# # Second-layer rows: diagonal-block loads and products moved to the end of the row from row 4 on, the vector engine's sum reordered, and waits and unused names tidied

A Trainium2 kernel in raw Bass, reviewed for correctness before it was run.

## The reference

~~~python
import numpy as np
import jax
import jax.numpy as jnp
def _softmax(x, axis=-1):
    return jax.nn.softmax(x, axis=axis)
def _gelu(x):
    return jax.nn.gelu(x, approximate=True)
def _silu(x):
    return jax.nn.silu(x)
def _sigmoid(x):
    return jax.nn.sigmoid(x)
def _layernorm(x, axis=-1, eps=1e-05):
    m = jnp.mean(x, axis=axis, keepdims=True)
    v = jnp.var(x, axis=axis, keepdims=True)
    return (x - m) / jnp.sqrt(v + eps)
def _scatter_add(tgt, idx, src, axis=0):
    return tgt.at[idx].add(src)
def _segment_sum(src, seg, n):
    return jax.ops.segment_sum(src, seg, n)
kernel_name = 'mk_adj_preln_d2_adj_r2_d24bcc'
def setup_inputs(seed: int=0):
    np.random.seed(seed)
    _w = jnp.asarray
    def _rec_inputs():
        import jax
        import jax.numpy as jnp
        _gk = jax.random.key(seed)
        x = -0.000929 + 1 * jax.random.normal(jax.random.fold_in(_gk, 1), (8192, 64), jnp.float32)
        _a = jax.random.bernoulli(jax.random.fold_in(_gk, 2), 0.000976562, (8192, 8192))
        _a = jnp.logical_or(_a, jnp.eye(8192, dtype=bool))
        _af = _a.astype(jnp.float32)
        _af = _af * jax.random.uniform(jax.random.fold_in(_gk, 3), (8192, 8192), jnp.float32, 0.05, 1)
        adj = _af
        return (x, adj)
    x, adj = _rec_inputs()
    def _L0_gnn_setup():
        import jax, jax.numpy as jnp
        import numpy as np
        P_DROP = 0.1
        key = jax.random.key(seed)
        k1, k2, k3 = jax.random.split(key, 3)
        N, D = (8192, 64)
        x = jax.random.normal(k1, (N, D), dtype=jnp.float32)
        adj = jax.random.uniform(k2, (N, N), dtype=jnp.float32)
        u = jax.random.uniform(k3, (N, D), dtype=jnp.float32)
        return {'x': x, 'adj': adj, 'u': u}
    _L0_gnn_all = _L0_gnn_setup()
    _L0_gnn_in = {k: v for k, v in _L0_gnn_all.items() if k in ('u',)}
    del _L0_gnn_all
    def _L1_gnn_setup():
        import jax, jax.numpy as jnp
        import numpy as np
        HOP = 2
        N = 8192
        HIDDEN = 64
        key = jax.random.key(seed)
        k1, k2, k3 = jax.random.split(key, 3)
        user_embs = jax.random.normal(k1, (N, HIDDEN), dtype=jnp.float32)
        adj = jax.random.uniform(k2, (N, N), dtype=jnp.float32)
        limit = float(np.sqrt(6.0 / (2 * HIDDEN + HIDDEN)))
        W = jax.random.uniform(k3, (HOP, 2 * HIDDEN, HIDDEN), dtype=jnp.float32, minval=-limit, maxval=limit)
        return {'user_embs': user_embs, 'adj': adj, 'W': W}
    _L1_gnn_all = _L1_gnn_setup()
    _L1_gnn_in = {k: v for k, v in _L1_gnn_all.items() if k in ('W',)}
    del _L1_gnn_all
    return {'x': x, 'adj': adj, 'L0_gnn_u': _L0_gnn_in['u'], 'L1_gnn_W': _L1_gnn_in['W']}
def reference(x, adj, L0_gnn_u, L1_gnn_W):
    import jax
    import jax.numpy as jnp
    def _L0_gnn_ref(x, adj, u):
        import jax, jax.numpy as jnp
        import numpy as np
        P_DROP = 0.1
        keep = (u >= P_DROP).astype(x.dtype)
        x_drop = x * keep / (1.0 - P_DROP)
        return jnp.matmul(adj, x_drop)
    def _L1_gnn_ref(user_embs, adj, W):
        import jax, jax.numpy as jnp
        import numpy as np
        HOP = 2
        N = 8192
        HIDDEN = 64
        x = user_embs
        for k in range(HOP):
            agg = adj @ x
            x = jnp.tanh(jnp.concatenate([agg, x], axis=1) @ W[k])
        return x
    h = jnp.maximum(_layernorm(x, axis=-1), 0.0)
    x = x + _L0_gnn_ref(h, adj, L0_gnn_u)
    h = jnp.maximum(_layernorm(x, axis=-1), 0.0)
    x = x + _L1_gnn_ref(h, adj, L1_gnn_W)
    return x
_drawn_inputs = setup_inputs
def setup_inputs(seed=0):
    import zlib
    import numpy as np
    out = dict(_drawn_inputs(seed))
    spreads = {}
    factors = {}
    for name, (base, spread) in spreads.items():
        noise = np.random.default_rng([zlib.crc32(name.encode()), seed]).standard_normal(out[name].shape)
        drawn = base * np.exp(spread * noise) if base else spread * noise
        out[name] = jnp.asarray(drawn.astype(out[name].dtype))
    for name, factor in factors.items():
        out[name] = (out[name] * factor).astype(out[name].dtype)
    return out
~~~

## The kernel before

This version passed the check below.

Parts that the change does not touch are left out, as marked.

~~~python
from contextlib import ExitStack
import numpy as np
import concourse.bass as bass
from concourse import mybir
N, D = 8192, 64
P = 128
BLK = 512
NB = N // BLK
Q = BLK // P
KT = N // P
SLOTS = 8
USES = NB // SLOTS
ITEMS = SLOTS // 2
SETS = range(1, NB // ITEMS)
SHORT = range(1, ITEMS + 1)
KEPT = {s: NB - 1 if s < 2 else s for s in (0, 1, *range(NB - ITEMS, NB))}
LATE = (NB - 3, NB - 2)
CUE = {a: ITEMS * a if a else 2 for a in (0, *SETS)}
AHEAD = (1, 2, 3)
PIECES = [1, 3, 4, 4, 4]
EPS = 1e-5
P_DROP = 0.1
F32 = mybir.dt.float32
BF16 = mybir.dt.bfloat16
ALU = mybir.AluOpType
ACT = mybir.ActivationFunctionType
AX = mybir.AxisListType
def rows_in(a):
    return ITEMS if a < SETS[-1] else ITEMS - 1
def fours_before(a):
# ... lines 31 to 44 left out
SHORT_BLOCKS = 1 + max(x[3] for t in SHORT for x in short_row(t))
SHORT_UNDER = 1 + max(x[4] for t in SHORT for x in short_row(t) if x[0])
# ... lines 47 to 57 left out
B_BLOCKS = SHORT_BLOCKS + SLOTS * fours_before(SETS[-1] + 1)
B_UNDER = SHORT_UNDER + ITEMS * fours_before(SETS[-1] + 1)
def diag_buffer(t):
    return 2 + t if t < 2 else t % 2
def row_at(r):
# ... lines 63 to 65 left out
def gnn_program(nc, adj, x, u, w, eye, out):
    with ExitStack() as ctx:
        def sb(name, shape, dt=F32):
            return ctx.enter_context(nc.sbuf_tensor(name, shape, dt))
        def bank(name, shape):
            return ctx.enter_context(nc.psum_tensor(name, shape, F32))
        def sem(name):
            return ctx.enter_context(nc.semaphore(name))
        ring = sb("ring", [P, SLOTS, Q * BLK])
        diag = sb("diag", [P, 4, Q * BLK])
        spare = sb("spare", [P, 2, Q * BLK])
        early = [spare[:, 1, :], spare[:, 0, :], diag[:, 2, :], diag[:, 3, :]]
        H = sb("H", [P, KT, 2 * D])
        X = sb("X", [P, KT, D])
        part = sb("part", [P, NB, BLK])
        per = BLK // D
        U_ = part[:, 0:KT // per, :].rearrange("p i (t d) -> p (i t) d", d=D)
        scratch = part[:, KT // per:KT // per + 2, :].rearrange("p i (t d) -> p (i t) d", d=D)
        cat2 = sb("cat2", [P, 2, BLK])
        cat = cat2[:, 0, :]
        fus = sb("fus", [P, BLK])
        low = first = sb("low", [P, BLK])
        hs = sb("hs", [P, Q, D])
        h2s = sb("h2s", [P, Q, D])
        xs = sb("xs", [P, Q, D])
        col = sb("col", [P, Q, D])
        xc = col
        ident = sb("ident", [P, P])
        eye2 = sb("eye2", [P, D])
        ws = sb("ws", [P, 2, D])
        zeros = sb("zeros", [P, BLK], BF16)
        epsb = sb("epsb", [P, 1])
        st = sb("st", [P, 6, KT])
        psU = bank("psU", [P, BLK])
# ... lines 100 to 105 left out
        slot_full = [sem(f"slot_full{k}") for k in range(SLOTS)]
        slot_free = [sem(f"slot_free{k}") for k in range(SLOTS)]
        diag_first = [sem(f"diag_first{t}") for t in range(ITEMS)]
        early_full = [sem(f"early_full{k}") for k in range(len(early))]
        diag_full, consts = sem("diag_full"), sem("consts")
        x_in = [sem(f"x_in{k}") for k in range(len(PIECES))]
        u_in = [sem(f"u_in{k}") for k in range(len(PIECES))]
        h0_ready, pre_var, pre_std = sem("h0_ready"), sem("pre_var"), sem("pre_std")
        zero_ready = sem("zero_ready")
        dchain, settled = sem("dchain"), sem("settled")
        a_v_done, a_v_out = sem("a_v_done"), sem("a_v_out")
        a_done, a_u_out, a_f_out, a_part, a_xp = [sem(n) for n in ("a_done", "a_u_out", "a_f_out", "a_part", "a_xp")]
        a_var, a_std, a_x1, a_h1 = sem("a_var"), sem("a_std"), sem("a_x1"), sem("a_h1")
        b_ahead = sem("b_ahead")
        b_hs, b_d1, b_T, b_hT, b_low, b_done, b_up, b_cat, b_fout = [sem(n) for n in (
            "b_hs", "b_d1", "b_T", "b_hT", "b_low", "b_done", "b_up", "b_cat", "b_fout")]
        b_z, b_h2s, b_h2, b_d3, b_d3out = [sem(n) for n in ("b_z", "b_h2s", "b_h2", "b_d3", "b_d3out")]
        b_col, b_under, b_added = sem("b_col"), sem("b_under"), sem("b_added")
        e_hs, e_T, e_hT, e_mm, e_sum, e_low, e_cat, e_z, e_th, e_o, e_out, e_last = [sem(n) for n in (
            "e_hs", "e_T", "e_hT", "e_mm", "e_sum", "e_low", "e_cat", "e_z", "e_th", "e_o", "e_out", "e_last")]
        block = ctx.enter_context(nc.Block())
        def settle(eng):
            eng.sem_inc(settled, 1)
        def slot(s):
            return ring[:, s % SLOTS, :]
        def bank_d1(t):
            return {1: psV, 2: psU}[t] if isinstance(t, int) and t in (1, 2) else psD1
        def kept(s):
# ... lines 134 to 136 left out
        def among(eng, b, a, least, then, otherwise):
# ... lines 138 to 141 left out
            else:
                with eng.If(b > least - 1):
                    then()
                with eng.Else():
                    otherwise()
        def slot_use(place, a=None, b=None):
            use = USES * NB + place // SLOTS
            return place % SLOTS, use if a is None else use + (a + 1) * b
        def number_of(number, a=None, b=None):
            return number if a is None else number + ITEMS * (a + 1) * b
        @block.sync
        def _(sp):
            last = 0
            for k, blocks in enumerate(PIECES):
# ... lines 156 to 158 left out
                for s in range(last, min(last + blocks, SLOTS)):
                    sp.dma_start(slot(s), adj[s]).then_inc(slot_full[s], 16)
                last += blocks
            for s in range(SLOTS, NB):
                sp.wait_ge(slot_free[s % SLOTS], s // SLOTS)
                sp.dma_start(slot(s), adj[s]).then_inc(slot_full[s % SLOTS], 16)
            with sp.Fori(1, NB) as i:
                for s in range(NB):
                    sp.wait_ge(slot_free[s % SLOTS], USES * i + s // SLOTS)
                    if s in KEPT:
                        settle(sp)
                        with sp.If(i == KEPT[s]):
                            sp.dma_start(kept(s), adj[KEPT[s] * NB + s]).then_inc(kept_full(s), 16)
                            sp.sem_inc(slot_full[s % SLOTS], 16)
                        with sp.Else():
                            sp.dma_start(slot(s), adj[i * NB + s]).then_inc(slot_full[s % SLOTS], 16)
                    else:
                        sp.dma_start(slot(s), adj[i * NB + s]).then_inc(slot_full[s % SLOTS], 16)
            def load(k, use, block):
                sp.wait_ge(slot_free[k], use)
                settle(sp)
                sp.dma_start(ring[:, k, :], block()).then_inc(slot_full[k], 16)
            def skip(k):
                sp.sem_inc(slot_free[k], 1)
            for t in SHORT:
                for is_under, s, _, place, _ in short_row(t):
                    if t == ITEMS and (is_under, s) == (False, CUE[0]):
                        sp.wait_ge(b_d3, t)
                        sp.dma_start(diag[:, diag_buffer(t), :], adj[(NB + 1) * (NB - 1 - t)]).then_inc(diag_full, 16)
                    m, use = slot_use(place)
                    block_at = NB * (NB - 1 - s) + NB + 1 - t if is_under else NB * (NB - 1 - t) + NB - 1 - s
                    sp.wait_ge(slot_free[m], use)
                    sp.dma_start(ring[:, m, :], adj[block_at]).then_inc(slot_full[m], 16)
            for k in (2, 3):
                sp.dma_start(early[k], adj[NB * (NB - 1 - k // 2) + 1 - k % 2]).then_inc(early_full[k], 16)
            for a in SETS:
                with sp.Fori(0, rows_in(a)) as b:
                    for is_under, s, least, place, _ in long_row(a):
                        if (is_under, s) == (False, CUE[a]):
                            sp.wait_ge(b_d3, ITEMS * a + 1 + b)
                            settle(sp)
                            where = NB * NB - 1 - (NB + 1) * (ITEMS * a + 1) - (NB + 1) * b
                            with sp.If(b % 2 == 0):
                                sp.dma_start(diag[:, 1, :], adj[where]).then_inc(diag_full, 16)
                            with sp.Else():
                                sp.dma_start(diag[:, 0, :], adj[where]).then_inc(diag_full, 16)
                        m, use = slot_use(place, a, b)
                        among(sp, b, a, least,
                              lambda: load(m, use, lambda: adj[
                                  NB * (NB - 1 - s) + NB - ITEMS * a - b if is_under else
                                  NB * NB - 1 - s - NB * (ITEMS * a + 1) - NB * b]),
                              lambda: skip(m))
            def load_tail(r, j, c, row):
                m, use = slot_use(B_BLOCKS + 2 * (r - 2) + j)
                load(m, use + c, lambda: adj[NB * row + 1 - j])
            with sp.Fori(0, 3) as c:
                for k in range(2, 2 + ITEMS):
                    for j in range(2):
                        load_tail(k, j, c, NB - 1 - k - ITEMS * c)
            m, use = slot_use(B_BLOCKS + 24)
            sp.wait_ge(slot_free[m], use)
            sp.dma_start(ring[:, m, :], adj[NB]).then_inc(slot_full[m], 16)
            for r in (14, 15):
                sp.wait_ge(e_o, r + 2)
                sp.dma_start(out[row_at(r)], X[:, tiles_at(r), :]
                             .rearrange("p q d -> p (q d)")).then_inc(e_last, 16)
            sp.wait_ge(e_last, 32)
        @block.tensor
        def _(pe):
            def open_bank(ps):
                nc.tensor.matmul(ps[:, :], zeros[:, 0:P], zeros[:, :], start=True, stop=False, skip_group_check=True)
            def one(ps, moving, h, start=False):
                for q in range(Q):
                    lo = D * (q % 2)
                    m = nc.tensor.matmul(ps[lo:lo + D, :], h(q), moving[:, q * BLK:(q + 1) * BLK],
                                         start=start and q < 2, stop=q >= Q - 2, skip_group_check=True)
                return m
            def two(ps, moving, h, start=False):
                for q in range(Q):
                    m = nc.tensor.matmul(ps[:, :], h(q), moving[:, q * BLK:(q + 1) * BLK],
                                         start=start and q == 0, stop=q == Q - 1, skip_group_check=True)
                return m
            def left(j):
                return lambda q: H[:, Q * j + q, 0:D]
            def both(j):
# ... lines 244 to 259 left out
            def row_a(i, first):
# ... lines 261 to 264 left out
                else:
# ... lines 266 to 269 left out
                    pe.wait_ge(slot_full[0], 16 * USES * i + 16)
                    pe.wait_ge(a_h1, 1)
                    pe.wait_ge(a_v_out, i)
                    with pe.If(i == KEPT[0]):
                        pe.wait_ge(kept_full(0), 16)
                        two(psV, kept(0), both(0), start=True).then_inc(slot_free[0], 1)
                    with pe.Else():
                        two(psV, slot(0), both(0), start=True).then_inc(slot_free[0], 1)
                    with pe.If(i > 1):
                        pe.wait_ge(a_u_out, 2 * i)
                        settle(pe)
                        first_layer_rows()
                    pe.wait_ge(a_u_out, 2 * i)
                    pe.wait_ge(a_f_out, i + 1)
                    open_bank(psU)
                    with pe.If(i < 2):
                        open_bank(psF)
                nc.tensor.matmul(psV[:, 0:1], zeros[:, 0:P], zeros[:, 0:1], start=False, stop=True,
                                 skip_group_check=True).then_inc(a_v_done, 1)
                for s in range(0 if first else 1, NB):
                    if first:
                        pe.wait_ge(h0_ready, 1 + sum(s >= sum(PIECES[:k + 1]) for k in range(len(PIECES))))
                        pe.wait_ge(slot_full[s % SLOTS], 16 * (s // SLOTS + 1))
                        m = one(psU, slot(s), left(s))
                        m.then_inc(slot_free[s % SLOTS], 1)
                        continue
                    pe.wait_ge(slot_full[s % SLOTS], 16 * (USES * i + s // SLOTS + 1))
                    def single():
                        one(psU, slot(s), left(s)).then_inc(slot_free[s % SLOTS], 1)
                    def single_kept():
                        pe.wait_ge(kept_full(s), 16)
                        one(psU, kept(s), left(s)).then_inc(slot_free[s % SLOTS], 1)
                    def fused():
                        pe.wait_ge(a_h1, s + 1)
                        two(psF, slot(s), both(s), start=s == 1).then_inc(slot_free[s % SLOTS], 1)
                    def fused_kept():
                        pe.wait_ge(kept_full(s), 16)
                        two(psF, kept(s), both(s), start=s == 1).then_inc(slot_free[s % SLOTS], 1)
                    def single_late():
                        one(psU, slot(s), left(s))
                    with pe.If(i < s + 1):
                        if KEPT.get(s) == s:
                            with pe.If(i == s):
                                single_kept()
                            with pe.Else():
                                single()
                        else:
                            single()
                    with pe.Else():
# ... lines 319 to 330 left out
                nc.tensor.matmul(psU[:, 0:1], zeros[:, 0:P], zeros[:, 0:1], start=False, stop=True,
                                 skip_group_check=True).then_inc(a_done, 1)
            row_a(0, True)
            pe.wait_ge(consts, 16 * 5)
# ... lines 335 to 338 left out
            def ahead(t):
                pe.wait_ge(diag_first[t], 16)
                pe.wait_ge(a_h1, NB - t)
                one(bank_d1(t), diag[:, diag_buffer(t), :], right_half(NB - 1 - t), start=True).then_inc(b_ahead, 1)
            pe.wait_ge(a_v_out, NB)
            ahead(1)
            pe.wait_ge(a_u_out, 2 * NB)
            first_layer_rows()
            for s in LATE:
                pe.wait_ge(a_h1, s + 1)
                one(psD1, slot(s), right_half(s), start=s == LATE[0]).then_inc(slot_free[s % SLOTS], 1)
            ahead(2)
            fixed = lambda h: lambda q: h[:, q, :]
            def row_b(t, a=None, b=None):
                pe.wait_ge(b_fout, t + 1)
                if a is None and t == 0:
                    open_bank(psF)
                pe.wait_ge(b_hs, t + 1)
                settle(pe)
                transposes(hs).then_inc(b_T, 1)
                rows = long_row(a) if a else short_row(t) if t else ()
                seen = False
                def diagonal(ps, h, back, there, start=True):
                    if a is None:
                        one(ps, diag[:, diag_buffer(t - back), :], fixed(h), start=start).then_inc(there, 1)
                    else:
                        with pe.If(b % 2 == 0):
                            one(ps, diag[:, 1 - back, :], fixed(h), start=True).then_inc(there, 1)
                        with pe.Else():
                            one(ps, diag[:, back, :], fixed(h), start=True).then_inc(there, 1)
                for is_under, s, least, place, number in rows:
                    if (a or t == ITEMS) and (is_under, s) == (False, CUE[a or 0]):
                        pe.wait_ge(diag_full, 16 * (t - ITEMS) + 16)
                        if a:
                            settle(pe)
                        diagonal(psD1, hs, 0, b_d1)
                    m, use = slot_use(place, a, b)
                    full = 16 * use + 16
                    def right():
                        pe.wait_ge(slot_full[m], full)
                        pe.wait_ge(b_h2, s + 2)
                        two(psF, ring[:, m, :], both(NB - 1 - s), start=s == 0).then_inc(slot_free[m], 1)
                    def below():
                        if not seen:
                            pe.wait_ge(b_col, t - 2)
                        pe.wait_ge(slot_full[m], full)
                        pe.wait_ge(b_added, nth + 1)
                        ps = (psU, psV)[number % 2]
                        one(ps, ring[:, m, :], fixed(col), start=True).then_inc(slot_free[m], 1)
                        nc.tensor.matmul(ps[:, 0:1], zeros[:, 0:P], zeros[:, 0:1], start=False, stop=True,
                                         skip_group_check=True).then_inc(b_under, 1)
                    def none_below():
                        pe.wait_ge(b_added, nth + 2)
                        pe.sem_inc(b_under, 1)
                        pass_slot()
                    def pass_slot():
                        pe.sem_inc(slot_full[m], 16)
                    if is_under:
                        nth = number_of(number, a, b)
                        among(pe, b, a, least, below, none_below)
                        seen = seen or least == 0
                    else:
                        among(pe, b, a, least, right, pass_slot)
                nc.tensor.matmul(psF[:, 0:1], zeros[:, 0:P], zeros[:, 0:1], start=False, stop=True,
                                 skip_group_check=True).then_inc(b_done, 1)
                if not a and t == 0:
                    pe.wait_ge(diag_first[0], 16)
                    diagonal(psD1, hs, 0, b_d1, start=False)
                    pe.sem_inc(b_d3, 1)
                else:
                    if not a and t in AHEAD:
                        pe.sem_inc(b_d1, 1)
                    pe.wait_ge(b_d3out, t)
                    pe.wait_ge(b_h2, t + 1)
                    if a:
                        settle(pe)
                    diagonal(psD3, h2s, 1, b_d3)
                pe.wait_ge(b_cat, t + 1)
                pe.wait_ge(b_hT, t + 1)
                weights(0).then_inc(b_z, 1)
                if a is None and t == 0:
                    ahead(3)
            for t in (0, *SHORT):
                row_b(t)
            for a in SETS:
                with pe.Fori(0, rows_in(a)) as b:
                    row_b(b + ITEMS * a + 1, a, b)
            def row_tail(r, k, c):
                ps = (psU, psV)[k % 2]
                for j in range(2):
# ... lines 429 to 437 left out
                    else:
                        pe.wait_ge(b_h2, NB + 1)
                    for q in range(Q):
                        lo = D * (q % 2)
# ... lines 442 to 445 left out
                nc.tensor.matmul(ps[:, 0:1], zeros[:, 0:P], zeros[:, 0:1], start=False, stop=True,
                                 skip_group_check=True).then_inc(e_mm, 1)
            def turn_tail(r):
                pe.wait_ge(e_hT, r + 1)
                pe.wait_ge(e_hs, r + 1)
                settle(pe)
                transposes(hs).then_inc(e_T, 1)
            def out_tail(r, k):
                pe.wait_ge(e_cat, r + 1)
# ... lines 455 to 460 left out
            turn_tail(0)
            pe.wait_ge(b_d3out, NB)
            one(psD3, diag[:, (NB - 1) % 2, :], fixed(h2s), start=True).then_inc(b_d3, 1)
            row_tail(1, 1, 0)
            turn_tail(1)
# ... lines 466 to 474 left out
            pe.wait_ge(e_sum, 14 + 2)
            one(psV, ring[:, m, :], left(0), start=True).then_inc(slot_free[m], 1)
            nc.tensor.matmul(psV[:, 0:1], zeros[:, 0:P], zeros[:, 0:1], start=False, stop=True,
                             skip_group_check=True).then_inc(e_mm, 1)
            turn_tail(14)
            out_tail(13, 1)
# ... lines 481 to 484 left out
        def _(act):
            act.dma_start(ident[:, :], eye).then_inc(consts, 16)
            act.dma_start(eye2[0:D, :], eye[0:D, 0:D]).then_inc(consts, 16)
            act.dma_start(eye2[D:P, :], eye[0:D, 0:D]).then_inc(consts, 16)
            act.dma_start(ws[0:D, :, :], w[:, D:2 * D, :].rearrange("k r c -> r k c")).then_inc(consts, 16)
            act.dma_start(ws[D:P, :, :], w[:, 0:D, :].rearrange("k r c -> r k c")).then_inc(consts, 16)
            last = 0
            for k, blocks in enumerate(PIECES):
                lo, hi = Q * last, Q * (last + blocks)
                last += blocks
                act.wait_ge(pre_var, k + 1)
                nc.scalar.activation(st[:, 2, lo:hi], st[:, 1, lo:hi],
                                     ACT.Sqrt, bias=epsb[:, 0:1], scale=1.0 / D).then_inc(pre_std, 1)
            with act.Fori(0, NB) as i:
                act.wait_ge(a_done, i + 1)
                nc.scalar.activation(cat[D:P, :], psU[D:P, :], ACT.Copy).then_inc(a_u_out, 1)
                act.wait_ge(a_var, i + 1)
                nc.scalar.activation(st[:, 2, 0:Q], st[:, 1, 0:Q], ACT.Sqrt, bias=epsb[:, 0:1],
                                     scale=1.0 / D).then_inc(a_std, 1)
            act.wait_ge(a_xp, NB)
            def row_b(t):
                act.wait_ge(b_T, t + 1)
                nc.scalar.activation(cat[0:D, :], psT[:, :], ACT.Copy).then_inc(b_hT, 1)
                if isinstance(t, int) and t in AHEAD:
                    act.wait_ge(b_ahead, t)
                    act.wait_ge(b_cat, t)
                else:
                    act.wait_ge(b_d1, t + 1)
                    if not isinstance(t, int):
                        act.wait_ge(b_cat, t)
                nc.scalar.activation(low[D:P, :], bank_d1(t)[0:D, :], ACT.Copy).then_inc(b_low, 1)
                act.wait_ge(b_h2, t + 1)
                act.wait_ge(b_d3, t + 1)
                act.wait_ge(b_z, t + 1)
                nc.scalar.activation(h2s[:, :, :], psZ[:, :].rearrange("p (q d) -> p q d", d=D),
                                     ACT.Tanh).then_inc(b_h2s, 1)
            for t in (0, *AHEAD):
                row_b(t)
            with act.Fori(AHEAD[-1] + 1, NB) as t:
                row_b(t)
            def turn_tail(r, k):
                act.wait_ge(e_T, r + 2)
                nc.scalar.activation(cat2[0:D, k % 2, :], psT[:, :], ACT.Copy).then_inc(e_hT, 1)
            def low_tail(r):
                act.wait_ge(e_sum, r + 3)
                nc.scalar.activation(low[D:P, :], fus[0:D, :], ACT.Copy).then_inc(e_low, 1)
            def out_tail(r):
                act.wait_ge(e_o, r + 1)
                act.wait_ge(e_z, r + 1)
                nc.scalar.activation(xs[:, :, :], psZ[:, :].rearrange("p (q d) -> p q d", d=D),
                                     ACT.Tanh).then_inc(e_th, 1)
# ... lines 536 to 547 left out
            out_tail(12)
            act.wait_ge(b_d3out, NB + 1)
            act.wait_ge(e_cat, 14)
            nc.scalar.activation(low[D:P, :], part[0:D, 0, :], ACT.Copy).then_inc(e_low, 1)
            turn_tail(14, 0)
            out_tail(13)
            act.wait_ge(e_sum, 14 + 3)
            nc.scalar.activation(low[D:P, :], fus[0:D, :], ACT.Copy).then_inc(e_low, 1)
            turn_tail(15, 1)
            out_tail(14)
            out_tail(15)
        @block.vector
        def _(dve):
# ... lines 561 to 565 left out
            def norm(xin, xc, sq_, n, k0, base, var_sem, var_value, std_sem, h_out):
# ... lines 567 to 571 left out
                link(nc.vector.tensor_tensor(sq_, xc, xc, ALU.mult), base)
                nc.vector.tensor_reduce(var, sq_, AX.X, ALU.add).then_inc(var_sem, 1)
                dve.wait_ge(std_sem, var_value)
                link(nc.vector.reciprocal(r, std), base)
# ... lines 576 to 599 left out
            with dve.Fori(0, NB) as i:
# ... lines 601 to 603 left out
                dve.wait_ge(a_f_out, i + 1)
                nc.vector.tensor_copy(first[:, :], psV[:, :]).then_inc(a_v_out, 1)
                dve.wait_ge(a_done, i + 1)
                dve.wait_ge(a_part, i + 1)
                dve.wait_ge(a_v_out, i + 1)
                nc.vector.tensor_tensor(fus[:, :], psF[:, :], first[:, :], ALU.add).then_inc(a_f_out, 1)
                dve.wait_ge(a_f_out, i + 2)
                nc.vector.tensor_tensor(cat[0:D, :], psU[0:D, :], fus[0:D, :], ALU.add).then_inc(a_u_out, 1)
                dve.wait_ge(a_xp, i + 1)
                rows = X[:, bass.ds(Q * i, Q), :]
# ... lines 614 to 616 left out
                settle(dve)
                nc.vector.tensor_copy(rows, xs[:, :, :]).then_inc(a_h1, 1)
                assert count[0] == per_row
            base0 += per_row * NB
            dve.wait_ge(a_h1, NB)
            dve.wait_ge(a_part, NB + 1)
            dve.sem_inc(b_fout, 1)
            dve.sem_inc(b_h2, 1)
            dve.sem_inc(b_added, 2)
            high = cat[D:P, :].unsqueeze(1)
            def turn_sum(t):
                own = bass.ds(NB - 1 - t, 1)
                done = t + 1
                if isinstance(t, int) and t == 0:
                    dve.wait_ge(b_done, done)
                    nc.vector.tensor_tensor(high, psF[D:P, :].unsqueeze(1), part[D:P, own, :], ALU.add).then_inc(b_up, 1)
                    nc.vector.tensor_copy(part[0:D, own, :], psF[0:D, :].unsqueeze(1)).then_inc(b_fout, 1)
                    dve.wait_ge(b_d1, 1)
                    dve.wait_ge(b_up, 1)
                    nc.vector.tensor_tensor(high, psD1[D:P, :].unsqueeze(1), high, ALU.add).then_inc(b_up, 1)
                    dve.wait_ge(b_up, 2)
                    dve.wait_ge(b_low, 1)
                    nc.vector.tensor_tensor(high, low[D:P, :].unsqueeze(1), high, ALU.add).then_inc(b_cat, 1)
                    return
                dve.wait_ge(b_z, t)
                if isinstance(t, int) and t in AHEAD:
                    dve.wait_ge(b_ahead, t)
                else:
                    dve.wait_ge(b_d1, t + 1)
                settle(dve)
                nc.vector.tensor_tensor(high, bank_d1(t)[D:P, :].unsqueeze(1), part[D:P, own, :], ALU.add).then_inc(b_up, 1)
                dve.wait_ge(b_up, 2 * t + 1)
                dve.wait_ge(b_low, t + 1)
                settle(dve)
                nc.vector.tensor_tensor(high, low[D:P, :].unsqueeze(1), high, ALU.add).then_inc(b_up, 1)
                dve.wait_ge(b_up, 2 * t + 2)
                dve.wait_ge(b_done, done)
                settle(dve)
                nc.vector.tensor_tensor(high, psF[D:P, :].unsqueeze(1), high, ALU.add).then_inc(b_cat, 1)
                nc.vector.tensor_copy(part[0:D, own, :], psF[0:D, :].unsqueeze(1)).then_inc(b_fout, 1)
            def end_row_b(t):
                turn_sum(t)
                if isinstance(t, int) and t == 0:
                    dve.sem_inc(b_d3out, 1)
                else:
                    dve.wait_ge(b_d3, t + 1)
                    dve.wait_ge(b_fout, t + 1)
                    settle(dve)
                    before = bass.ds(NB - t, 1)
                    lo = part[0:D, before, :]
                    nc.vector.tensor_tensor(lo, psD3[0:D, :].unsqueeze(1), lo, ALU.add)
                    nc.vector.tensor_copy(part[D:P, before, :], psD3[D:P, :].unsqueeze(1)).then_inc(b_d3out, 1)
                dve.wait_ge(b_h2s, t + 1)
                settle(dve)
                nc.vector.tensor_copy(H[:, bass.ds(Q * (NB - 1) - Q * t, Q), 0:D], h2s[:, :, :]).then_inc(b_h2, 1)
            def sums(t, a=None, b=None):
                for is_under, s, least, _, number in long_row(a) if a else short_row(t):
                    if not is_under:
                        continue
                    nth = number_of(number, a, b)
                    def add():
                        dve.wait_ge(b_under, nth + 1)
                        dve.wait_ge(b_added, nth + 1)
                        nc.vector.tensor_tensor(part[:, NB - 1 - s, :], (psU, psV)[number % 2][:, :],
                                                part[:, NB - 1 - s, :], ALU.add).then_inc(b_added, 1)
                    def no_add():
                        dve.wait_ge(b_under, nth + 1)
# ... lines 684 to 697 left out
            def sum_tail(r, k):
# ... lines 699 to 702 left out
                nc.vector.tensor_tensor(fus[:, :].unsqueeze(1), (psU, psV)[k % 2][:, :].unsqueeze(1),
                                        part[:, bass.ds(NB - 1 - r, 1), :], ALU.add).then_inc(e_sum, 1)
                dve.wait_ge(e_sum, r + 3)
                dve.wait_ge(e_low, r + 1)
                nc.vector.tensor_tensor(cat2[D:P, k % 2, :], fus[D:P, :], low[D:P, :], ALU.add).then_inc(e_cat, 1)
            def out_tail(r):
                dve.wait_ge(e_th, r + 2)
                settle(dve)
                rows = X[:, tiles_at(r), :]
                nc.vector.tensor_tensor(rows, xs[:, :, :], rows, ALU.add).then_inc(e_o, 1)
            sum_tail(0, 0)
            dve.wait_ge(b_d3, NB + 1)
            nc.vector.tensor_tensor(part[0:D, 0, :], psD3[0:D, :], part[0:D, 0, :], ALU.add)
            nc.vector.tensor_copy(part[D:P, 0, :], psD3[D:P, :]).then_inc(b_d3out, 1)
            with dve.Fori(0, 6) as c:
                for k in range(1, 3):
# ... lines 719 to 722 left out
            out_tail(12)
            dve.wait_ge(b_d3out, NB + 1)
            dve.wait_ge(e_z, 13)
            dve.wait_ge(e_low, 15)
            nc.vector.tensor_tensor(cat2[D:P, 0, :], part[D:P, 0, :], low[D:P, :], ALU.add).then_inc(e_cat, 1)
            out_tail(13)
            dve.wait_ge(e_cat, 15)
            dve.wait_ge(e_mm, 15)
            nc.vector.tensor_tensor(fus[:, :], psV[:, :], part[:, 1, :], ALU.add).then_inc(e_sum, 1)
            dve.wait_ge(e_sum, 14 + 3)
            dve.wait_ge(e_low, NB)
            nc.vector.tensor_tensor(cat2[D:P, 1, :], fus[D:P, :], low[D:P, :], ALU.add).then_inc(e_cat, 1)
            out_tail(14)
            out_tail(15)
        @block.gpsimd
        def _(pool):
            pool.sem_inc(a_part, 1)
            with pool.Fori(0, NB) as i:
                pool.wait_ge(a_f_out, i + 2)
                settle(pool)
                nc.gpsimd.tensor_copy(part[D:P, bass.ds(i, 1), :], fus[D:P, :].unsqueeze(1)).then_inc(a_part, 1)
            pool.wait_ge(a_part, NB + 1)
            pool.wait_ge(a_h1, NB)
            nc.gpsimd.tensor_copy(hs[:, :, :], H[:, Q * (NB - 1):, D:2 * D]).then_inc(b_hs, 1)
            def row_b(t, seen):
                pool.wait_ge(b_T, t)
                pool.wait_ge(b_d1, t)
                settle(pool)
                nc.gpsimd.tensor_copy(hs[:, :, :], H[:, bass.ds(Q * (NB - 1) - Q * t, Q), D:2 * D]).then_inc(b_hs, 1)
                if seen is None:
                    return
                if not isinstance(seen, int) or seen > 0:
                    pool.wait_ge(b_under, seen)
                pool.wait_ge(b_h2, t)
                settle(pool)
                nc.gpsimd.tensor_copy(col[:, :, :], H[:, bass.ds(Q * (NB + 1) - Q * t, Q), 0:D]).then_inc(b_col, 1)
# ... lines 759 to 763 left out
            def h2_of(r):
                pool.wait_ge(e_T, r + 1)
                settle(pool)
                nc.gpsimd.tensor_copy(hs[:, :, :], H[:, tiles_at(r), 0:D]).then_inc(e_hs, 1)
            def store(r):
                pool.wait_ge(e_o, r + 2)
                settle(pool)
                pool.dma_start(out[row_at(r)], X[:, tiles_at(r), :]
                               .rearrange("p q d -> p (q d)")).then_inc(e_out, 16)
            pool.wait_ge(b_d1, NB)
            nc.gpsimd.tensor_copy(hs[:, :, :], H[:, Q * (NB - 1):, 0:D]).then_inc(e_hs, 1)
            pool.wait_ge(b_h2, NB + 1)
# ... lines 776 to 783 left out
def kernel(x, adj, L0_gnn_u, L1_gnn_W):
# ... lines 785 to 797 left out
    ins = {k: nc.dram_tensor(f"{k}_dram", a.shape, F32, kind="ExternalInput").ap() for k, a in arrays.items()}
    out = nc.dram_tensor("out_dram", (NB, P, Q * D), F32, kind="ExternalOutput").ap()
# ... lines 800 to 804 left out
~~~

## The change

The change simplifies the second-layer row code. From row 4 on, each diagonal adjacency block is now loaded after the row's other blocks and multiplied after the row's `psF` group closes, so the mid-row `CUE` table and the `diagonal` helper go away. Row 0, row 4 and the looped rows share one summing order on the vector engine: `psF` first, then `psD1`, then the shifted half in `low`. Rows 1 to 3 keep their products computed ahead; two implied waits are dropped, an explicit one is added in `fused_kept`, and unused names are removed.

~~~diff
--- before.py
+++ after.py
@@ -14,9 +14,8 @@
 SETS = range(1, NB // ITEMS)
 SHORT = range(1, ITEMS + 1)
 KEPT = {s: NB - 1 if s < 2 else s for s in (0, 1, *range(NB - ITEMS, NB))}
 LATE = (NB - 3, NB - 2)
-CUE = {a: ITEMS * a if a else 2 for a in (0, *SETS)}
 AHEAD = (1, 2, 3)
 PIECES = [1, 3, 4, 4, 4]
 EPS = 1e-5
 P_DROP = 0.1
@@ -83,9 +82,10 @@
         scratch = part[:, KT // per:KT // per + 2, :].rearrange("p i (t d) -> p (i t) d", d=D)
         cat2 = sb("cat2", [P, 2, BLK])
         cat = cat2[:, 0, :]
         fus = sb("fus", [P, BLK])
-        low = first = sb("low", [P, BLK])
+        low = sb("low", [P, BLK])
+        first = low
         hs = sb("hs", [P, Q, D])
         h2s = sb("h2s", [P, Q, D])
         xs = sb("xs", [P, Q, D])
         col = sb("col", [P, Q, D])
@@ -114,9 +114,9 @@
         zero_ready = sem("zero_ready")
         dchain, settled = sem("dchain"), sem("settled")
         a_v_done, a_v_out = sem("a_v_done"), sem("a_v_out")
         a_done, a_u_out, a_f_out, a_part, a_xp = [sem(n) for n in ("a_done", "a_u_out", "a_f_out", "a_part", "a_xp")]
-        a_var, a_std, a_x1, a_h1 = sem("a_var"), sem("a_std"), sem("a_x1"), sem("a_h1")
+        a_var, a_std, a_h1 = sem("a_var"), sem("a_std"), sem("a_h1")
         b_ahead = sem("b_ahead")
         b_hs, b_d1, b_T, b_hT, b_low, b_done, b_up, b_cat, b_fout = [sem(n) for n in (
             "b_hs", "b_d1", "b_T", "b_hT", "b_low", "b_done", "b_up", "b_cat", "b_fout")]
         b_z, b_h2s, b_h2, b_d3, b_d3out = [sem(n) for n in ("b_z", "b_h2s", "b_h2", "b_d3", "b_d3out")]
@@ -181,34 +181,33 @@
             def skip(k):
                 sp.sem_inc(slot_free[k], 1)
             for t in SHORT:
                 for is_under, s, _, place, _ in short_row(t):
-                    if t == ITEMS and (is_under, s) == (False, CUE[0]):
-                        sp.wait_ge(b_d3, t)
-                        sp.dma_start(diag[:, diag_buffer(t), :], adj[(NB + 1) * (NB - 1 - t)]).then_inc(diag_full, 16)
                     m, use = slot_use(place)
                     block_at = NB * (NB - 1 - s) + NB + 1 - t if is_under else NB * (NB - 1 - t) + NB - 1 - s
                     sp.wait_ge(slot_free[m], use)
                     sp.dma_start(ring[:, m, :], adj[block_at]).then_inc(slot_full[m], 16)
+                if t >= ITEMS:
+                    sp.wait_ge(b_d3, t)
+                    sp.dma_start(diag[:, diag_buffer(t), :], adj[(NB + 1) * (NB - 1 - t)]).then_inc(diag_full, 16)
             for k in (2, 3):
                 sp.dma_start(early[k], adj[NB * (NB - 1 - k // 2) + 1 - k % 2]).then_inc(early_full[k], 16)
             for a in SETS:
                 with sp.Fori(0, rows_in(a)) as b:
                     for is_under, s, least, place, _ in long_row(a):
-                        if (is_under, s) == (False, CUE[a]):
-                            sp.wait_ge(b_d3, ITEMS * a + 1 + b)
-                            settle(sp)
-                            where = NB * NB - 1 - (NB + 1) * (ITEMS * a + 1) - (NB + 1) * b
-                            with sp.If(b % 2 == 0):
-                                sp.dma_start(diag[:, 1, :], adj[where]).then_inc(diag_full, 16)
-                            with sp.Else():
-                                sp.dma_start(diag[:, 0, :], adj[where]).then_inc(diag_full, 16)
                         m, use = slot_use(place, a, b)
                         among(sp, b, a, least,
                               lambda: load(m, use, lambda: adj[
                                   NB * (NB - 1 - s) + NB - ITEMS * a - b if is_under else
                                   NB * NB - 1 - s - NB * (ITEMS * a + 1) - NB * b]),
                               lambda: skip(m))
+                    sp.wait_ge(b_d3, ITEMS * a + 1 + b)
+                    settle(sp)
+                    where = NB * NB - 1 - (NB + 1) * (ITEMS * a + 1) - (NB + 1) * b
+                    with sp.If(b % 2 == 0):
+                        sp.dma_start(diag[:, 1, :], adj[where]).then_inc(diag_full, 16)
+                    with sp.Else():
+                        sp.dma_start(diag[:, 0, :], adj[where]).then_inc(diag_full, 16)
             def load_tail(r, j, c, row):
                 m, use = slot_use(B_BLOCKS + 2 * (r - 2) + j)
                 load(m, use + c, lambda: adj[NB * row + 1 - j])
             with sp.Fori(0, 3) as c:
@@ -221,9 +220,9 @@
             for r in (14, 15):
                 sp.wait_ge(e_o, r + 2)
                 sp.dma_start(out[row_at(r)], X[:, tiles_at(r), :]
                              .rearrange("p q d -> p (q d)")).then_inc(e_last, 16)
-            sp.wait_ge(e_last, 32)
+            sp.wait_ge(e_last, 16 * 2)
         @block.tensor
         def _(pe):
             def open_bank(ps):
                 nc.tensor.matmul(ps[:, :], zeros[:, 0:P], zeros[:, :], start=True, stop=False, skip_group_check=True)
@@ -289,10 +288,9 @@
                 for s in range(0 if first else 1, NB):
                     if first:
                         pe.wait_ge(h0_ready, 1 + sum(s >= sum(PIECES[:k + 1]) for k in range(len(PIECES))))
                         pe.wait_ge(slot_full[s % SLOTS], 16 * (s // SLOTS + 1))
-                        m = one(psU, slot(s), left(s))
-                        m.then_inc(slot_free[s % SLOTS], 1)
+                        one(psU, slot(s), left(s)).then_inc(slot_free[s % SLOTS], 1)
                         continue
                     pe.wait_ge(slot_full[s % SLOTS], 16 * (USES * i + s // SLOTS + 1))
                     def single():
                         one(psU, slot(s), left(s)).then_inc(slot_free[s % SLOTS], 1)
@@ -302,8 +300,9 @@
                     def fused():
                         pe.wait_ge(a_h1, s + 1)
                         two(psF, slot(s), both(s), start=s == 1).then_inc(slot_free[s % SLOTS], 1)
                     def fused_kept():
+                        pe.wait_ge(a_h1, s + 1)
                         pe.wait_ge(kept_full(s), 16)
                         two(psF, kept(s), both(s), start=s == 1).then_inc(slot_free[s % SLOTS], 1)
                     def single_late():
                         one(psU, slot(s), left(s))
@@ -357,22 +356,9 @@
                 settle(pe)
                 transposes(hs).then_inc(b_T, 1)
                 rows = long_row(a) if a else short_row(t) if t else ()
                 seen = False
-                def diagonal(ps, h, back, there, start=True):
-                    if a is None:
-                        one(ps, diag[:, diag_buffer(t - back), :], fixed(h), start=start).then_inc(there, 1)
-                    else:
-                        with pe.If(b % 2 == 0):
-                            one(ps, diag[:, 1 - back, :], fixed(h), start=True).then_inc(there, 1)
-                        with pe.Else():
-                            one(ps, diag[:, back, :], fixed(h), start=True).then_inc(there, 1)
                 for is_under, s, least, place, number in rows:
-                    if (a or t == ITEMS) and (is_under, s) == (False, CUE[a or 0]):
-                        pe.wait_ge(diag_full, 16 * (t - ITEMS) + 16)
-                        if a:
-                            settle(pe)
-                        diagonal(psD1, hs, 0, b_d1)
                     m, use = slot_use(place, a, b)
                     full = 16 * use + 16
                     def right():
                         pe.wait_ge(slot_full[m], full)
@@ -400,20 +386,32 @@
                     else:
                         among(pe, b, a, least, right, pass_slot)
                 nc.tensor.matmul(psF[:, 0:1], zeros[:, 0:P], zeros[:, 0:1], start=False, stop=True,
                                  skip_group_check=True).then_inc(b_done, 1)
-                if not a and t == 0:
-                    pe.wait_ge(diag_first[0], 16)
-                    diagonal(psD1, hs, 0, b_d1, start=False)
-                    pe.sem_inc(b_d3, 1)
+                if a is None and t < ITEMS:
+                    pe.wait_ge(diag_first[t], 16)
                 else:
-                    if not a and t in AHEAD:
+                    pe.wait_ge(diag_full, 16 * (t - ITEMS) + 16)
+                if a is None:
+                    if t in AHEAD:
                         pe.sem_inc(b_d1, 1)
-                    pe.wait_ge(b_d3out, t)
-                    pe.wait_ge(b_h2, t + 1)
-                    if a:
-                        settle(pe)
-                    diagonal(psD3, h2s, 1, b_d3)
+                    else:
+                        one(psD1, diag[:, diag_buffer(t), :], fixed(hs), start=t > 0).then_inc(b_d1, 1)
+                    if t == 0:
+                        pe.sem_inc(b_d3, 1)
+                    else:
+                        pe.wait_ge(b_d3out, t)
+                        pe.wait_ge(b_h2, t + 1)
+                        one(psD3, diag[:, diag_buffer(t - 1), :], fixed(h2s), start=True).then_inc(b_d3, 1)
+                else:
+                    for last, (ps, h, there) in enumerate(((psD1, hs, b_d1), (psD3, h2s, b_d3))):
+                        if last:
+                            pe.wait_ge(b_d3out, t)
+                            pe.wait_ge(b_h2, t + 1)
+                        with pe.If(b % 2 == 0):
+                            one(ps, diag[:, 1 - last, :], fixed(h), start=True).then_inc(there, 1)
+                        with pe.Else():
+                            one(ps, diag[:, last, :], fixed(h), start=True).then_inc(there, 1)
                 pe.wait_ge(b_cat, t + 1)
                 pe.wait_ge(b_hT, t + 1)
                 weights(0).then_inc(b_z, 1)
                 if a is None and t == 0:
@@ -509,10 +507,8 @@
                     act.wait_ge(b_ahead, t)
                     act.wait_ge(b_cat, t)
                 else:
                     act.wait_ge(b_d1, t + 1)
-                    if not isinstance(t, int):
-                        act.wait_ge(b_cat, t)
                 nc.scalar.activation(low[D:P, :], bank_d1(t)[0:D, :], ACT.Copy).then_inc(b_low, 1)
                 act.wait_ge(b_h2, t + 1)
                 act.wait_ge(b_d3, t + 1)
                 act.wait_ge(b_z, t + 1)
@@ -625,36 +621,31 @@
             dve.sem_inc(b_added, 2)
             high = cat[D:P, :].unsqueeze(1)
             def turn_sum(t):
                 own = bass.ds(NB - 1 - t, 1)
-                done = t + 1
-                if isinstance(t, int) and t == 0:
-                    dve.wait_ge(b_done, done)
-                    nc.vector.tensor_tensor(high, psF[D:P, :].unsqueeze(1), part[D:P, own, :], ALU.add).then_inc(b_up, 1)
+                if isinstance(t, int) and t in AHEAD:
+                    part1 = part[D:P, own, :]
+                    dve.wait_ge(b_z, t)
+                    dve.wait_ge(b_ahead, t)
+                    nc.vector.tensor_tensor(high, bank_d1(t)[D:P, :].unsqueeze(1), part1, ALU.add).then_inc(b_up, 1)
+                    dve.wait_ge(b_up, 2 * t + 1)
+                    dve.wait_ge(b_low, t + 1)
+                    nc.vector.tensor_tensor(high, low[D:P, :].unsqueeze(1), high, ALU.add).then_inc(b_up, 1)
+                    dve.wait_ge(b_up, 2 * t + 2)
+                    dve.wait_ge(b_done, t + 1)
+                    nc.vector.tensor_tensor(high, psF[D:P, :].unsqueeze(1), high, ALU.add).then_inc(b_cat, 1)
                     nc.vector.tensor_copy(part[0:D, own, :], psF[0:D, :].unsqueeze(1)).then_inc(b_fout, 1)
-                    dve.wait_ge(b_d1, 1)
-                    dve.wait_ge(b_up, 1)
-                    nc.vector.tensor_tensor(high, psD1[D:P, :].unsqueeze(1), high, ALU.add).then_inc(b_up, 1)
-                    dve.wait_ge(b_up, 2)
-                    dve.wait_ge(b_low, 1)
-                    nc.vector.tensor_tensor(high, low[D:P, :].unsqueeze(1), high, ALU.add).then_inc(b_cat, 1)
                     return
-                dve.wait_ge(b_z, t)
-                if isinstance(t, int) and t in AHEAD:
-                    dve.wait_ge(b_ahead, t)
-                else:
-                    dve.wait_ge(b_d1, t + 1)
+                dve.wait_ge(b_done, t + 1)
                 settle(dve)
-                nc.vector.tensor_tensor(high, bank_d1(t)[D:P, :].unsqueeze(1), part[D:P, own, :], ALU.add).then_inc(b_up, 1)
+                nc.vector.tensor_tensor(high, psF[D:P, :].unsqueeze(1), part[D:P, own, :], ALU.add).then_inc(b_up, 1)
+                nc.vector.tensor_copy(part[0:D, own, :], psF[0:D, :].unsqueeze(1)).then_inc(b_fout, 1)
                 dve.wait_ge(b_up, 2 * t + 1)
+                dve.wait_ge(b_d1, t + 1)
+                nc.vector.tensor_tensor(high, psD1[D:P, :].unsqueeze(1), high, ALU.add).then_inc(b_up, 1)
+                dve.wait_ge(b_up, 2 * t + 2)
                 dve.wait_ge(b_low, t + 1)
-                settle(dve)
-                nc.vector.tensor_tensor(high, low[D:P, :].unsqueeze(1), high, ALU.add).then_inc(b_up, 1)
-                dve.wait_ge(b_up, 2 * t + 2)
-                dve.wait_ge(b_done, done)
-                settle(dve)
-                nc.vector.tensor_tensor(high, psF[D:P, :].unsqueeze(1), high, ALU.add).then_inc(b_cat, 1)
-                nc.vector.tensor_copy(part[0:D, own, :], psF[0:D, :].unsqueeze(1)).then_inc(b_fout, 1)
+                nc.vector.tensor_tensor(high, low[D:P, :].unsqueeze(1), high, ALU.add).then_inc(b_cat, 1)
             def end_row_b(t):
                 turn_sum(t)
                 if isinstance(t, int) and t == 0:
                     dve.sem_inc(b_d3out, 1)
~~~

## The check

The check is the build for the chip, then a run in the instruction-level simulator with its race detector on. The run must end, and the outputs must be finite and agree with the reference within bounds. The ways it can end:

A. it passes
B. a data race: two accesses to the same memory (SBUF, PSUM or DRAM) that nothing orders, a PSUM bank conflict among them
C. a semaphore race: a wait that different increments can meet, or an increment or clear that is not ordered with a wait and can change what the wait sees
D. deadlock or hang: instructions wait on each other for ever, whether the build finds the cycle, the simulator stops, or the run times out
E. NaN or inf turns up in an output or on the way
F. wrong values: finite, but they differ from the reference by more than the check allows
G. a read of memory that was never written or still holds another tile's data, or an access out of bounds
H. the build refuses the kernel: no space, an operand or instruction that the hardware rules do not allow, or a check of the builder such as low-precision accumulation
I. the chip stops the program with an error

## The review, before the run

Rows run t = 0, 1..4, then 5..8, 9..12 and 13..15. Rows 1..3 take the `AHEAD` path.

**Diagonal buffers.** SP overwrites buffer `t % 2` after `sp.wait_ge(b_d3, t)`. Row 0 brings `b_d3` to 1 and row r brings it to r+1. So the wait follows row t-1's D3, the last reader of block t-2 in that buffer. For t=4, row 3's D3 reads `diag_buffer(2)` = 0, and block 4 goes to 0. For t=5, row 4's D3 reads buffer 1, and block 5 goes to 1. In the loops an even b means an odd t, so SP writes `diag[:, 1]`. PE then reads `1 - last` = 1 for D1 and 0 for D3; odd b mirrors this. The tail reads `(NB - 1) % 2` = 1, matching t=15. Buffers 2 and 3 are refilled by `early` only after `b_d3 >= 4`; their last readers are D3 of rows 1 and 2.

**`diag_full`.** Row 4 waits for 16, row 5 for 32 and row 15 for 192, with one DMA per row. The next DMA needs the current row's D3, so two never share the count in flight.

**SP and PE cycle.** SP issues every block of row t before it waits on `b_d3 >= t`, which comes from row t-1. PE needs the diagonal only after those blocks. Neither waits on something behind itself.

**Row-end cycle.** PE issues D1, D3, then waits on `b_cat`. DVE needs `b_done`, `b_d1`, `b_low`; ACT needs `b_T` and `b_d1` for `b_low`. D3 needs `b_d3out >= t` and `b_h2 >= t+1`, both from row t-1. There is no loop. The under-block sums must already precede `turn_sum`, since the old code also waited on `b_done` there.

**Dropped `act.wait_ge(b_cat, t)`.** This is the most suspicious line, because ACT overwrites `low` while DVE may still read row t-1's value. In row t-1 ACT waited for `b_z >= t`. PE issues that `weights(0)` only after `pe.wait_ge(b_cat, t)`, and `b_cat` follows the read of `low`. Row t's D1, which ACT also awaits, comes after the same wait. The overwrite is ordered.

**Dropped `dve.wait_ge(b_z, t)`.** The first op overwrites `cat[D:P]`, which `weights(0)` of row t-1 read. `end_row_b(t-1)` waited for `b_h2s >= t`, which ACT raises only after `b_z >= t`. This is ordered too.

**`b_up`.** Row 0 gives 2 and rows 1..3 bring it to 8. Row 4's first op makes 9 = 2t+1 and its second makes 10 = 2t+2. Every trip adds two.

**PSUM.** `psF` is read by the first op and the copy; PE's next row waits on `b_fout` and has already passed `b_cat`. `psD1` is rewritten only after the previous `b_cat`, which covers both readers. ACT reads partitions 0..63 while DVE reads 64..127, which are different quadrants. The Trainium skill's PSUM page allows different quadrants of one bank together. Row 0 keeps `start=False` on the accumulated `LATE` products, and row 4 starts fresh. `psD3` is still guarded by `b_d3out`.

**`hs`.** Pool replaces it after `b_T >= t` and `b_d1 >= t`, so the later D1 only delays the copy. Rows 1..3 do not read `hs` in D1, so their `sem_inc` is sound. The extra `diag_first[t]` waits are already met.

**`fused_kept`.** It is reached at s=1, i=15; `a_h1 >= 2` holds long before.

**Removed `settle` calls.** The remaining dynamic-slice op with a register wait, the first sum, keeps its `settle`. The others match passing code: phase-A DVE ops follow several register waits without one, and PE enters `If(i == KEPT[0])` straight after a register wait.

**Numerics.** Only the order of three fp32 additions changes. Operand shapes match the old row-0 branch.

Least trust: the missing `settle` before the two `pe.If` blocks, and whether elided lines still name `CUE` or `a_x1`.

A 86%, B 4%, C 2%, D 3%, E 0.5%, F 1.5%, G 0.5%, H 2%, I 0.5%.

Forecast: A

## The result

The version passed the check.

## Why

The run passed, so what follows traces the ordering in the code. No variant with a line left out is shown.

**Diagonal buffers.** From row 4 on, SP loads block t only after `sp.wait_ge(b_d3, t)`. Row 0 adds 1 with `pe.sem_inc(b_d3, 1)` and each later row adds 1 with D3, so row t-1's D3 brings the count to t. That D3 reads block t-2, which sits in the buffer block t takes (`t % 2`). In the loops an even b is an odd t. SP then writes `diag[:, 1, :]`, and PE reads `diag[:, 1 - last, :]`: buffer 1 for D1 and buffer 0, holding block t-1, for D3. Swapping `1 - last` and `last` would multiply the wrong blocks and give finite wrong values (not run).

**No cycle between SP and PE.** On SP, the wait on `b_d3` stands before the DMA of block t. On PE, row t's D3 stands after `pe.wait_ge(diag_full, 16 * (t - ITEMS) + 16)`. SP waits for row t-1's D3, which is already behind that point. A wait for t+1 would have needed row t's D3, which itself needs the DMA still to be issued, and both engines would stop (not run).

**`diag_full`.** Row 4 waits for 16 and row 15 for 192, one DMA per row. The next DMA waits for this row's D3, so increments from two transfers never mix.

**`low` without `act.wait_ge(b_cat, t)`.** In row t-1 ACT waits for `b_z` at t. PE raises that with `weights(0)`, placed after `pe.wait_ge(b_cat, t + 1)`, which in row t-1 is `b_cat` at t. DVE's read of `low` is complete by then, so the removed wait was implied. Row t's D1, which ACT awaits through `b_d1`, stands after the same PE wait and gives the order a second time.

**`cat[D:P]` without `dve.wait_ge(b_z, t)` from row 4 on.** `end_row_b(t-1)` waits for `b_h2s` at t, and ACT raises that only after `b_z` reaches t. The old contents have been consumed.

**The sum on DVE.** Each step after the first reads the `high` written by the step before, behind `b_up` at 2t+1 and 2t+2. Every row adds two, rows 1 to 3 included: 8 before row 4, then 9 and 10.

**PSUM.** From row 4 on, `psD1` starts afresh after the previous row's `b_cat`, which follows DVE's read directly and ACT's through `b_low`. ACT reads partitions 0..63 and DVE 64..127. Row 0 keeps `start=False` through `start=t > 0`, so its D1 still adds to the `LATE` products in that bank. `psF` opens again behind `b_fout` and `b_cat`.

**Pool.** It waits for `b_d1` at t, now raised at the end of row t-1, before filling `hs` for row t. From Pool, PE's row t-1 needs `b_hs` at t and `b_col` at t-3, both of which Pool gives in its own row t-1, so the later D1 closes no loop. In rows 1 to 3 `b_d1` is a bare `sem_inc`. Those rows read `hs` only in `transposes(hs)`, and Pool also waits for `b_T`.

**Not settled.** What `settle` does for the builder is not shown; the pass shows only that the removed calls were not needed here. The order of DVE's under-block sums lies in lines left out. The size of the numerical margin and the effect on run time are not shown.

## On a chip

The simulator pass leaves open whether ACT and DVE may read `psD1` together on silicon; the Trainium skill's "PSUM — Partial Sum Buffer" page measures different quadrants of one bank as free of collisions, which covers partitions 0..63 against 64..127. Timing on a chip, and the effect of D1 now standing at the end of the row, rest on nothing shown.

## The review in hindsight

The forecast was right. The deciding step was to look for a replacement for each removed wait instead of trusting it: `low` through `b_z` back to `pe.wait_ge(b_cat, t)`, and `cat` through `b_h2s`. The second was to place SP's `b_d3` wait against PE's `diag_full` wait with row numbers.

Two places were argued thinly, though neither hid a fault. On `hs` the review says the later D1 "only delays the copy". The loop that had to be excluded runs through Pool's later `col` copy and PE's `pe.wait_ge(b_col, t - 2)`; counting `b_col` at t-3 for row t-1 closes it.

On `settle` it argued by likeness to code that passed, such as `with pe.If(i == KEPT[0])` straight after a wait. That is fair evidence, but it does not explain the rule, and the review rightly kept this as the place of least trust. Its other open point, elided lines that might still name `CUE` or `a_x1`, could not be settled from what was printed; the pass shows that none did so in the build.

## What to carry to other kernels

When a change drops a wait as redundant, name the chain that still gives it: the later semaphore already waited on, the instruction that raises it, and the wait in front of that instruction. When a load and its use move to the end of a row, write down which row's increment frees the buffer and check that it lies before, never after, the wait on that load. Follow the delayed semaphore to every engine that waits on it, because one that now goes on later may owe something to the engine that delayed it. A bare `sem_inc` on an engine's queue should stand for completion only where another semaphore, or an explicit drain in front of it, covers the data, since the Trainium skill's PSUM page states that a sequencer-only increment can fire while a matmul is still in flight.
